# A change to a kernel

A Trainium2 kernel in raw Bass. Each change is traced through the code before it is run; then its result is given, and at the end why.

## The inputs

From the reference program:

~~~python
kernel_name = 'mk_hybrid_d1_jaxref_r8_f1d7cb'
~~~

The reference program's inputs, by name, type and shape:

~~~text
L0_attn_a_hidden_states: float32 [1, 2048, 256]
L0_attn_a_Wq: float32 [256, 384]
L0_attn_a_Wk: float32 [256, 384]
L0_attn_a_Wv: float32 [256, 384]
L0_attn_a_Wa: float32 [256, 6]
L0_attn_a_Wb: float32 [256, 6]
L0_attn_a_Wg: float32 [256, 384]
L0_attn_a_Wo: float32 [384, 256]
L0_attn_a_conv_q: float32 [384, 4]
L0_attn_a_conv_k: float32 [384, 4]
L0_attn_a_conv_v: float32 [384, 4]
L0_attn_a_rms_w: float32 [64]
L0_attn_b_Wq: float32 [256, 256]
L0_attn_b_Wkv: float32 [256, 64]
L0_attn_b_Wk: float32 [64, 256]
L0_attn_b_Wv: float32 [64, 256]
L0_attn_b_Wo: float32 [256, 256]
L0_ffn_gate_up_proj: float32 [8, 352, 256]
L0_ffn_down_proj: float32 [8, 256, 176]
L0_ffn_router_w: float32 [8, 256]
~~~

## The kernel

This version passes the check below. Parts that the changes do not touch are left out, as marked.

~~~python
from contextlib import ExitStack
import numpy as np
import concourse.bass as bass
from concourse import mybir
P = 128
F32 = mybir.dt.float32
F32R = mybir.dt.float32r
BF16 = mybir.dt.bfloat16
I32 = mybir.dt.int32
U32 = mybir.dt.uint32
ALU = mybir.AluOpType
ACT = mybir.ActivationFunctionType
AX = mybir.AxisListType
T, D = 2048, 256
KD = D // P
CH = 512
NCH = T // CH
TPC = CH // P
PAD = 4
EPS = 1e-5
HA, HV, TAPS = 6, 64, 4
# ... lines 22 to 25 left out
SLOT_TILES = 23
HB, HD = 16, 16
LAT = 64
PERSIST = 16
WIN = PERSIST + 2 * P
HG = HB // 2
STK = 3 * HD
# ... lines 33 to 35 left out
def now(it, k=1, n=1):
    return (it + 1) * n + k
def before(it, k=1, n=1):
    return it * n + k
def build(nc, t, out):
    ctx = ExitStack()
    with ctx:
        def sb(name, shape, dt=F32):
            return ctx.enter_context(nc.sbuf_tensor(name, shape, dt))
        def sem(name):
            return ctx.enter_context(nc.semaphore(name))
# ... lines 47 to 51 left out
        xTh = sb("xTh", [P, KD, PAD + T], F32R)
        xTl = sb("xTl", [P, KD, PAD + T], F32R)
        xn = sb("xn", [P, T // P, D])
        stats = sb("stats", [P, TPC, 6])
        meanvar = sb("meanvar", [P, TPC, 2])
        rstd = sb("rstd", [P, TPC])
        vareps = sb("vareps", [P, TPC])
        minus_half = sb("minus_half", [P, 32])
        ident = sb("ident_sb", [P, P])
        bank = [ctx.enter_context(nc.psum_tensor(f"bank{i}", [P, 2, CH], F32)) for i in range(4)]
# ... lines 62 to 65 left out
        def xcols(it, t0=0, n=TPC):
            return x[:, bass.ds(it * (TPC * D) + t0 * D, n * D)]
        class Tail:
            def __init__(self, ph, base=0):
                self.turn0 = 0
                self.base = base
                self.y_ready = early_sem(f"y_ready{ph}")
                self.x_new = early_sem(f"x_new{ph}")
                self.stat_ready = early_sem(f"stat{ph}")
                self.mv_ready = early_sem(f"mv{ph}")
                self.vareps_ready = early_sem(f"vareps{ph}")
                self.rstd_ready = early_sem(f"rstd{ph}")
                self.xn_ready = early_sem(f"xn{ph}")
                self.xT_ready = early_sem(f"xT{ph}")
                self.xh_ready = early_sem(f"xh{ph}")
                self.xl_ready = early_sem(f"xl{ph}")
# ... lines 82 to 112 left out
        def tail_pe(pe, tl, it):
            pe.wait_ge(tl.xn_ready, now(it + tl.turn0, TPC, TPC))
            for k in range(KD):
                for i in range(TPC):
                    last = pe.transpose(psY[:, k, i * P:(i + 1) * P], xn[:, it * TPC + i, k * P:(k + 1) * P], ident[:])
# ... lines 118 to 178 left out
        recurrence(nc, ctx, rec_ctx, rec_wts, x, xn, xTh, xTl, yT, psY, bank, tl, credit, tail_stats_dve, tail_xn_dve, tail_split_dve,
                   tail_pool, tail_pe, tail_act, early_sem, ident, minus_half, m)
        nc.clear_and_free_semaphores(early_sems)
        nc.all_engine_barrier()
        ffn_sems = {}
# ... lines 184 to 191 stand in the diff
def recurrence_weights(nc, ctx, prep, t, sem):
    def sb(name, shape, dt=F32):
        return ctx.enter_context(nc.sbuf_tensor(name, shape, dt))
    wfh, wfl = sb("wfh", [P, KD, TAPS, 2 * P], F32R), sb("wfl", [P, KD, TAPS, 2 * P], F32R)
    wvh, wvl = sb("wvh", [P, KD, VT * P], F32R), sb("wvl", [P, KD, VT * P], F32R)
    wgh, wgl = sb("wgh", [P, KD, GT * P], F32R), sb("wgl", [P, KD, GT * P], F32R)
    woh, wol = sb("woh", [P, GT, D], F32R), sb("wol", [P, GT, D], F32R)
# ... lines 199 to 205 left out
    def pb(name, shape, dt=F32):
        return prep.enter_context(nc.sbuf_tensor(name, shape, dt))
# ... lines 208 to 229 left out
    def load(sp):
        for dst, src in loads:
            sp.dma_start(dst, src).then_inc(a_in, 16)
# ... lines 233 to 245 left out
        for h, l, raw in ((wvh, wvl, wv_raw), (wabh, wabl, wab_raw)):
# ... lines 247 to 265 left out
        for h, l, raw in ((wgh, wgl, wg_raw), (woh, wol, wo_raw)):
# ... lines 267 to 270 left out
def recurrence(nc, octx, ctx, wts, x, xn, xTh, xTl, yT, psY, bank, tl, credit, tail_stats_dve, tail_xn_dve, tail_split_dve,
               tail_pool, tail_pe, tail_act, osem, ident, minus_half, m):
    wfh, wfl, wvh, wvl, wgh, wgl, woh, wol, wabh, wabl, sel, selr, headsum, convv, rmsw, sscale = wts
    with ctx:
        def sb(name, shape, dt=F32):
            return ctx.enter_context(nc.sbuf_tensor(name, shape, dt))
        sem = osem
# ... lines 278 to 328 left out
        with nc.Block() as block:
            @block.tensor
            def _(pe):
                credit(pe, (vg_ready, NVG), (f_ready, 1), (ab_ready, 1), (beta_ready, 1), (alpha_ready, 1),
                       (ss_ready, 1), (rT_ready, 1), (rb_ready, 1), (tl.y_ready, 1), (tl.xT_ready, 1))
                def angles(it, u):
# ... lines 335 to 337 left out
                    for j in range(TAPS):
                        for k in range(KD):
                            cols = bass.ds(it * CH + PAD - TAPS + 1 + j, CH)
                            for wt, xx in ((wfh, xTh), (wfl, xTh), (wfh, xTl)):
                                last = pe.matmul(psV[:, u], wt[:, k, j, u * P:(u + 1) * P], xx[:, k, cols],
# ... lines 343 to 346 left out
                def project(it, dst, wh, wl, c0, c1):
                    n = 0
                    for k in range(KD):
                        cols = bass.ds(it * CH + PAD, CH)
                        for wt, xx in ((wh, xTh), (wl, xTh), (wh, xTl)):
                            last = pe.matmul(dst, wt[:, k, c0:c1], xx[:, k, cols],
# ... lines 353 to 369 left out
                def betas(it):
# ... lines 371 to 374 left out
                    for u in range(UNITS):
                        pe.matmul(psB[:, u], sel[:, 2 + u], sgh[:], start=True, stop=False)
                        last = pe.matmul(psB[:, u], sel[:, 2 + u], sgl[:], start=False, stop=True)
                    last.then_inc(beta_ready, 1)
                def alphas(it):
                    pe.wait_ge(o2_ready, before(it, GT, GT))
                    for u in range(UNITS):
                        pe.matmul(psF[:, u], sel[:, u], sgh[:], start=True, stop=False)
                        last = pe.matmul(psF[:, u], sel[:, u], sgl[:], start=False, stop=True)
                    last.then_inc(alpha_ready, 1)
                def squares(it):
                    for g in range(GT):
                        pe.wait_ge(sq_ready, now(it, g + 1, GT))
                        for i in range(TPC):
                            last = pe.matmul(psB[:, 0, i * HA:(i + 1) * HA], sq[:, g, i * P:(i + 1) * P],
# ... lines 390 to 392 left out
                def rms_transposed(it, ahead):
# ... lines 394 to 396 left out
                    for i in range(TPC):
                        last = pe.transpose(psB[0:HA, 1, i * P:(i + 1) * P], rms[:, i * HA:(i + 1) * HA], ident[:])
                    last.then_inc(rT_ready, 1)
                def rms_spread(it):
                    pe.wait_ge(rl_ready, now(it))
                    for u in range(UNITS):
                        pe.matmul(psF[:, u], selr[0:HA, u], rmsh[:], start=True, stop=False)
                        last = pe.matmul(psF[:, u], selr[0:HA, u], rmsl[:], start=False, stop=True)
# ... lines 405 to 506 left out
            def _(dve):
# ... lines 508 to 525 left out
                def taps(it, j):
                    for i in range(VT):
                        src = vraw[:, i, PAD - TAPS + 1 + j:PAD - TAPS + 1 + j + CH]
# ... lines 529 to 619 left out
class Routed:
    def __init__(self, nc, octx, t, sem):
        def sb(name, shape, dt=F32):
            return octx.enter_context(nc.sbuf_tensor("f_" + name, shape, dt))
# ... lines 624 to 635 left out
        self.both = sb("both", [P, NE, TH], BF16)
# ... lines 637 to 651 left out
        self.small_in, self.w_in = sem("f_small_in"), sem("f_w_in")
# ... lines 653 to 656 left out
        self.y_out = [sem(f"f_y_out{i}") for i in range(YB)]
        self.got = [sem(f"f_got{i}") for i in range(GB)]
        self.mix_done, self.x_new = sem("f_mix"), sem("f_xnew")
        self.st_done, self.mv_done, self.ve_done, self.rstd_done = sem("f_st"), sem("f_mv"), sem("f_ve"), sem("f_rstd")
        self.xn_done, self.xT_done, self.xh_done, self.xl_done = sem("f_xn"), sem("f_xT"), sem("f_xh"), sem("f_xl")
    def load(self, sp, t):
        sp.dma_start(self.r_raw[:], t["wr"].rearrange("(k p) m -> p k m", p=P)).then_inc(self.small_in, 16)
        sp.dma_start(self.t_raw[:], t["tri"]).then_inc(self.small_in, 16)
        sp.dma_start(self.lower[:], t["lower"].broadcast_to([P, NE * NE])).then_inc(self.small_in, 16)
        sp.dma_start(self.tile_index[:], t["tile"]).then_inc(self.small_in, 16)
        for k in range(KD):
            sp.dma_start(self.gu[:, k], t["wgu"][k * P:(k + 1) * P]).then_inc(self.w_in, 16)
        sp.wait_ge(self.prep, 1)
        for h in range(2):
            sp.dma_start(self.xs[h].rearrange("(t p) d -> p t d", p=P),
                         self.zero[:].unsqueeze(1).broadcast_to([P, SLOT_TILES, D])).then_inc(self.filled, 16)
# ... lines 673 to 676 left out
    def prepare(self, dve):
        dve.wait_ge(self.small_in, 64)
        dve.tensor_copy(self.wr[:, :, 0], self.r_raw[:]).then_inc(self.prep, 1)
        dve.tensor_copy(self.tri[:], self.t_raw[:])
# ... lines 681 to 687 stand in the diff
NTH = T // P // 2
NU = 2 * NTH
NG = 2 * SLOT_TILES
TAKEN, RANKED, COPIED, EXPERTS_KNOWN, SLOTS_KNOWN, DIFF_KNOWN, SHARED = 2, 10, 12, 19, 29, 32, 35
def routed(turn, h, n):
    return (2 * turn + h) * SHARED + n
def tile_no(turn, j):
    return turn * NG + j
def unit_no(turn, c):
# ... lines 697 to 705 stand in the diff
            mm = pe.matmul(dst[:, i * 2 * NE:i * 2 * NE + NE], xTl[:, k, cols], m.wr[:, k, 0],
                           start=False, stop=True, skip_group_check=True)
    mm.then_inc(m.lg_ready, 1)
def pe_ranks(pe, m, turn, h, dst):
    pe.wait_ge(m.route, routed(turn, h, RANKED))
    chosen = m.both[:].rearrange("p e i -> p (e i)")
    pe.matmul(dst[:, 0:NE * NTH], m.tri[:], chosen, start=True, stop=True)
    pe.matmul(dst[:, NE * NTH:2 * NE * NTH], m.ones[:], chosen, start=True, stop=True).then_inc(m.pre_ready, 1)
class Routing:
    def __init__(self, dve, m, turn, h):
        self.dve, self.m, self.turn, self.h, self.n = dve, m, turn, h, 0
# ... lines 717 to 720 left out
    def take(self, src):
# ... lines 722 to 754 left out
    def experts(self):
        dve, m = self.dve, self.m
        self.step(dve.tensor_reduce(m.cnt[:], m.tot[:].rearrange("p (e i) -> p e i", e=NE), AX.X, ALU.add))
        self.step(dve.tensor_scalar(m.tiles_e[:], m.cnt[:], P / 2 - 0.5, 1.0 / P, ALU.add, ALU.mult))
        self.step(dve.tensor_scalar(m.tiles_e[:], m.tiles_e[:], MAGIC, -MAGIC, ALU.add, ALU.add))
        self.step(dve.tensor_tensor_scan(m.ends[:], m.ones8[:, 0:NE], m.tiles_e[:], 0.0, ALU.mult, ALU.add))
        self.step(dve.tensor_tensor(m.past[:], m.tile_index[:].unsqueeze(2).broadcast_to([1, SLOT_TILES, NE]),
                                    m.ends[0:1].unsqueeze(1).broadcast_to([1, SLOT_TILES, NE]), ALU.is_ge))
        self.step(dve.tensor_reduce(m.eidf[:], m.past[:], AX.X, ALU.add))
        self.step(dve.tensor_scalar(m.eid[:, self.h], m.eidf[:], NE - 1.0, 2.0 * FH, ALU.min, ALU.mult))
        assert self.n == EXPERTS_KNOWN
# ... lines 766 to 804 left out
def pool_gather(pool, m, back, turn, c):
    h, i, n = c // NTH, c % NTH, unit_no(turn, c)
    if i == 0:
        for r in range(YB):
            pool.wait_ge(m.y_out[r], 16 * uses(tile_no(turn, (h + 1) * SLOT_TILES), r, YB))
    if n >= GB:
        pool.wait_ge(m.x_new, n - GB + 1)
    for e in range(2):
        pool.indirect_dma_start(back[:, n % GB, e], None, m.ys[h],
                                bass.IndirectOffsetOnAxis(m.slots[:, h, e, i:i + 1], 0)).then_inc(m.got[n % GB], 16)
def pool_deviation(pool, m, vareps, meanvar, rstd, minus_half, c):
    pool.wait_ge(m.mv_done, c + 1)
    pool.tensor_scalar(vareps[:, 0:1], meanvar[:, 0, 1:2], EPS, None, ALU.add).then_inc(m.ve_done, 1)
    pool.wait_ge(m.ve_done, c + 1)
    pool.wait_ge(m.xn_done, c)
    pool.tensor_tensor(rstd[:, 0:1], vareps[:, 0:1], minus_half[:, 0:1], ALU.pow).then_inc(m.rstd_done, 1)
def dve_mix(dve, m, back, xblk, turn, c):
    n = unit_no(turn, c)
    dve.wait_ge(m.got[n % GB], 32 * (n // GB + 1))
    dve.scalar_tensor_tensor(xblk(c), back[:, n % GB, 0], m.share[:, 0, c:c + 1], xblk(c), ALU.mult, ALU.add)\
       .then_inc(m.mix_done, 1)
    dve.wait_ge(m.mix_done, n + 1)
    dve.scalar_tensor_tensor(xblk(c), back[:, n % GB, 1], m.share[:, 1, c:c + 1], xblk(c), ALU.mult, ALU.add)\
       .then_inc(m.x_new, 1)
def dve_unit_stats(dve, m, stats, meanvar, xblk, c):
    dve.wait_ge(m.x_new, c + 1)
    dve.bn_stats(stats[:, 0, :], xblk(c)).then_inc(m.st_done, 1)
    dve.wait_ge(m.st_done, c + 1)
    if c > 0:
        dve.wait_ge(m.rstd_done, c)
    dve.bn_aggr(meanvar[:, 0, :], stats[:, 0, :]).then_inc(m.mv_done, 1)
def dve_unit_norm(dve, m, xn, meanvar, rstd, xblk, c):
    dve.wait_ge(m.rstd_done, c + 1)
    dve.tensor_scalar(xn[:, c], xblk(c), meanvar[:, 0, 0:1], rstd[:, 0:1], ALU.subtract, ALU.mult).then_inc(m.xn_done, 1)
def pe_unit_transposed(pe, m, xn, ident, psZ, c, users=1):
    pe.wait_ge(m.xn_done, c + 1)
    if c >= users:
        pe.wait_ge(m.xl_done, c - users + 1)
    for k in range(KD):
        mm = pe.transpose(psZ[:, k * P:(k + 1) * P], xn[:, c, k * P:(k + 1) * P], ident[:])
    mm.then_inc(m.xT_done, 1)
def act_unit_high(act, m, xTh, psZ, c):
    act.wait_ge(m.xT_done, c + 1)
    act.activation(xTh[:, :, c * P:(c + 1) * P], psZ[:, 0:D].rearrange("p (k c) -> p k c", k=KD), ACT.Copy).then_inc(m.xh_done, 1)
def dve_unit_low(dve, m, xTh, xTl, psZ, c):
    dve.wait_ge(m.xh_done, c + 1)
    dve.tensor_tensor(xTl[:, :, c * P:(c + 1) * P], psZ[:, 0:D].rearrange("p (k c) -> p k c", k=KD),
                      xTh[:, :, c * P:(c + 1) * P].bitcast(F32), ALU.subtract).then_inc(m.xl_done, 1)
def experts(nc, m, back, x, xn, xTh, xTl, stats, meanvar, vareps, rstd, minus_half, bank, osem, sems, ident, last,
            at=None, out=None, stored=None):
# ... lines 855 to 859 left out
    ctx = ExitStack()
    def sem(name):
        if name not in sems:
            sems[name] = osem("f_" + name)
        return sems[name]
    with ctx:
        def sb(name, shape, dt=F32):
            return ctx.enter_context(nc.sbuf_tensor(f"f{turn + 1}_{name}", shape, dt))
# ... lines 868 to 875 left out
            at.raw_in(sb("raw", [P, 1152]))
# ... lines 877 to 886 left out
        def xblk(c):
# ... lines 888 to 895 left out
        with nc.Block() as block:
            @block.sync
            def _(sp):
                def load(j):
                    g = tiles(j)
                    sp.wait_ge(m.sent[j // NT], 256 * (turn + 1))
                    if g >= XB:
                        sp.wait_ge(tx_done, g - XB + 1)
                    sp.dma_start(xin[:, g % XB], m.xs[j // NT][j % NT * P:(j % NT + 1) * P]).then_inc(x_in[g % XB], 16)
# ... lines 905 to 1138 left out
def expert_inputs(a):
    gup = np.asarray(a["L0_ffn_gate_up_proj"])
    lower = (np.arange(NE)[None, :] < np.arange(NE)[:, None]).astype(np.float32).reshape(1, -1)
    return {
        "wgu": gup.transpose(2, 0, 1).reshape(D, NE * 2 * FH),
        "wd": np.concatenate([np.asarray(a["L0_ffn_down_proj"]).transpose(2, 0, 1),
                              np.zeros((FH, NE, 2 * FH - D), np.float32)], 2).reshape(FH, NE * 2 * FH),
        "wr": np.asarray(a["L0_ffn_router_w"]).T,
        "lower": lower,
# ... lines 1148 to 1154 stand in the diff
    SLOTS = HB // 2
    NQUAD = SLOTS // 2
    HV1 = HD + 1
    CG = 32
    SCALE = HD ** -0.5
    LEAD = 2
    ctx = ExitStack()
# ... lines 1162 to 1180 stand in the diff
        VP = sb("VP", [P, NQUAD, 4 * CG])
        OT = sb("OT", [P, NQUAD * P])
        prob = sb("prob", [P, 2, 2, 2 * 2 * P])
        pp = sb("pp", [P, 2 * P])
        m = sb("m", [P, 2, SLOTS])
        mp = sb("mp", [P, 2, SLOTS])
        nm = sb("nm", [P, 2, HB])
        nmT = sb("nmT", [HB, 2, P], F32R)
# ... lines 1189 to 1211 stand in the diff
        k_ready, kh_done, kl_done = sem("b_k"), sem("b_kh"), sem("b_kl")
        v_ready, v_done = sem("b_v"), sem("b_vdone")
        q_in, k_in = [sem("b_q_in0"), sem("b_q_in1")], [sem("b_k_in0"), sem("b_k_in1")]
# ... lines 1215 to 1225 left out
        xn_done, xT_ready, xh_done, xl_done = sem("b_xn"), sem("b_xT"), sem("b_xh"), sem("b_xl")
        def quad(n, u):
            return NQUAD * n + u
        def halves(n):
            return 96 * (n // 2 + 1)
        def ring(n):
            return slice((n % RING) * P, (n % RING + 1) * P)
        def ring2(hc):
            return slice((2 * hc % RING) * P, (2 * hc % RING + 2) * P)
        def xblk(b):
            return x[:, b * D:(b + 1) * D]
        NSTEP = NQUAD + 1
        PERIODS = NB + 4
        PROJ = {}
        for hc in range(1, NHC):
            PROJ[2 * hc - 2, 0] = ("lat", hc)
# ... lines 1242 to 1255 stand in the diff
                        sp.wait_ge(q_pads, 2)
                    if hc >= 3:
                        sp.wait_ge(t_ready, quad(2 * hc - 5, NQUAD))
                    for half in range(2):
                        for blk, src in enumerate((qh, ql, qh)):
                            rows = slice(64 * half + HD * blk, 64 * half + HD * blk + HD)
                            sp.dma_start(QS[rows, :, ring2(hc)].bitcast(F32),
                                         src[64 * half:64 * half + 64].bitcast(F32)).then_inc(q_in[hc % 2], 16)
                def stack_k(hc):
                    sp.wait_ge(kl_done, hc + 1)
                    if hc == 0:
                        sp.wait_ge(k_pads, 2)
                    if hc >= 3:
                        sp.wait_ge(t_ready, quad(2 * hc - 4, NQUAD))
                    for half in range(2):
                        for blk, src in enumerate((kh, kh, kl)):
                            rows = slice(64 * half + HD * blk, 64 * half + HD * blk + HD)
                            sp.dma_start(KS[rows, :, ring2(hc)].bitcast(F32),
                                         src[64 * half:64 * half + 64].bitcast(F32)).then_inc(k_in[hc % 2], 16)
                def max_rows(n):
                    sp.wait_ge(nmt_done, n + 1)
                    for half in range(2):
                        row = 64 * half + 3 * HD
                        sp.dma_start(QS[row:row + 1, :, ring(n)].bitcast(F32),
                                     nmT[half * SLOTS:(half + 1) * SLOTS, n % 2].bitcast(F32)).then_inc(nm_in[n % 2], 16)
# ... lines 1281 to 1284 left out
                for i in range(HB // 2):
                    c = i % 4 * CG
                    sp.dma_start(VP[i * PERSIST:(i + 1) * PERSIST, i // 4:NQUAD:2, c:c + HV1],
                                 V[0:PERSIST, 0].rearrange("p (g i) d -> p g i d", g=2)[:, :, i]).then_inc(vp_in, 16)
                for n in range(PERIODS):
                    if 0 <= n - 1 < NB:
                        max_rows(n - 1)
                    hc = n // 2 + 1
                    if hc < NHC and n % 2 == 0:
                        stack_q(hc)
# ... lines 1295 to 1303 stand in the diff
                    r = 64 * half
                    pool.tensor_copy(KP[r:r + STK, :, half * PERSIST:(half + 1) * PERSIST],
                                     KS[r:r + STK, :, 0:PERSIST]).then_inc(kp_done, 1)
                    for i in range(NQUAD):
                        c = (2 * i + half) * PERSIST
                        pool.tensor_copy(KPT[r:r + STK + 1].rearrange("p (g i) c -> p g i c", g=2)[:, :, i, c:c + PERSIST],
                                         KS[r:r + STK + 1].rearrange("p (g i) c -> p g i c", g=2)[:, :, i, 0:PERSIST])\
# ... lines 1311 to 1316 stand in the diff
                    pool.tensor_tensor(rstd[:, 0:1], vareps[:, 0:1], minus_half[:, 0:1], ALU.pow).then_inc(rstd_done, 1)
                def keep(b, u):
                    pool.wait_ge(e_done, quad(b, u + 1))
                    halves_of = prob[:, quad(b, u) % 2].rearrange("p h (i w k) -> p (h i) w k", i=2, w=2)
# ... lines 1321 to 1325 left out
                for n in range(PERIODS):
                    b = n - LEAD
                    for u in range(NSTEP):
                        if 0 <= b < NB and u >= 1:
# ... lines 1330 to 1335 stand in the diff
                    n = 0
                    for k in range(KD):
                        for w, xx in ((wh, xTh), (wl, xTh), (wh, xTl)):
                            mm = pe.matmul(dst, w[name][:, k, c0:c1], xx[:, k, hc * 2 * P:(hc + 1) * 2 * P],
# ... lines 1340 to 1342 left out
                def task(what, hc):
                    if what == "lat":
                        if hc == 0:
                            pe.wait_ge(wl_done, 1)
                        else:
# ... lines 1348 to 1353 stand in the diff
                            pe.wait_ge(wl_done, 2)
                        pe.wait_ge(latl_done, hc + 1)
                        if hc >= 2:
                            pe.wait_ge(nmt_done, 2 * hc - 2)
                        for g in range(KD):
                            mm = project(psJ[:, g * 2 * P:(g + 1) * 2 * P], "bq", g * P, (g + 1) * P, hc)
                        mm.then_inc(q_ready, 1)
                    elif what == "k":
                        if hc == 0:
                            pe.wait_ge(wl_done, 3)
                        pe.wait_ge(ql_done, hc + 1)
                        if 2 * hc - 2 >= 4:
                            pe.wait_ge(xl_done, 2 * hc - 5)
                        for g in range(KD):
                            for n, (w, z) in enumerate(((wh, lath), (wl, lath), (wh, latl))):
                                mm = pe.matmul(psJ[:, g * 2 * P:(g + 1) * 2 * P], w["bk"][:, g * P:(g + 1) * P], z[:],
                                               start=n == 0, stop=n == 2)
                        mm.then_inc(k_ready, 1)
                    else:
                        if hc == 0:
                            pe.wait_ge(wl_done, 4)
# ... lines 1375 to 1382 left out
                def scores(n, u):
# ... lines 1384 to 1396 left out
                    for i in range(2):
                        for half in range(2):
                            rows = slice(64 * half, 64 * half + STK)
# ... lines 1400 to 1423 left out
                def transposed(b, u):
# ... lines 1425 to 1431 left out
                    for i in range(2):
                        for w in range(2):
                            if b == 0 and w == 0:
                                continue
                            for half in range(2):
                                rows = slice(64 * half, 64 * half + 64)
# ... lines 1438 to 1452 left out
                def values_persist(b):
                    if b == 0:
                        pe.wait_ge(pp_zero, 1)
                        pe.wait_ge(vp_in, 16 * HB // 2)
# ... lines 1457 to 1464 left out
                def values(b, u):
# ... lines 1466 to 1468 left out
                    for w in range(2):
                        if b == 0 and w == 0:
                            continue
                        for i in range(2):
                            for half in range(2):
                                j = 2 * i + half
                                c = (2 * i + w) * P
                                mm = pe.matmul(psO[CG * j:CG * j + HV1, u * P:(u + 1) * P], V[:, (b - 1 + w) % RING, 4 * u + j],
                                               prob[:, quad(b, u) % 2, half, c:c + P],
                                               start=False, stop=True, skip_group_check=True)
# ... lines 1479 to 1485 stand in the diff
                    mm.then_inc(o_ready, 1)
                def max_transposed(n):
                    pe.wait_ge(nm_done, n + 1)
                    if n % 2 == 1 and n // 2 + 2 <= NHC - 1:
                        pe.wait_ge(latl_done, n // 2 + 3)
                    elif n % 2 == 0 and n // 2 + 1 <= NHC - 1:
                        pe.wait_ge(kl_done, n // 2 + 2)
                    elif n >= 4:
                        pe.wait_ge(xl_done, n - 3)
                    pe.transpose(psJ[0:HB, 0:P], nm[:, n % 2], ident[:]).then_inc(mt_ready, 1)
                def out_transposed(b):
# ... lines 1497 to 1499 left out
                    for k in range(KD):
                        mm = pe.transpose(psY[:, k * P:(k + 1) * P], on[:, k * P:(k + 1) * P], ident[:])
                    mm.then_inc(oT_ready, 1)
                def project_out(b):
                    pe.wait_ge(ol_done, b + 1)
                    if b == 0:
                        pe.wait_ge(wl_done, 5)
# ... lines 1507 to 1512 left out
                def tail_transposed(b):
                    pe.wait_ge(xn_done, b + 1)
# ... lines 1515 to 1525 left out
                for n in range(PERIODS):
                    b = n - LEAD
                    for u in range(NSTEP):
# ... lines 1529 to 1542 left out
                        if u == 0 and 0 <= b - 1 < NB:
                            values(b - 1, NQUAD - 1)
# ... lines 1545 to 1550 left out
                        if (n, u) in PROJ:
                            task(*PROJ[n, u])
                        if u == 1 and 0 <= n - 1 < NB:
                            max_transposed(n - 1)
                        if u == 3 and 0 <= n - 3 < NB:
# ... lines 1556 to 1561 stand in the diff
                    if what == "lat":
                        act.wait_ge(lat_ready, hc + 1)
                        if hc > 0:
                            act.wait_ge(v_ready, hc)
                        act.activation(lath[:], psJ[0:LAT, 0:2 * P], ACT.Copy).then_inc(lath_done, 1)
                    elif what == "q":
                        act.wait_ge(q_ready, hc + 1)
                        if hc > 0:
                            act.wait_ge(q_in[(hc - 1) % 2], halves(hc - 1))
                        act.activation(qh[:].rearrange("p k c -> p (k c)"), psJ, ACT.Copy).then_inc(qh_done, 1)
                    elif what == "k":
                        act.wait_ge(k_ready, hc + 1)
                        if hc > 0:
                            act.wait_ge(k_in[(hc - 1) % 2], halves(hc - 1))
                        act.activation(kh[:].rearrange("p k c -> p (k c)"), psJ, ACT.Copy).then_inc(kh_done, 1)
                    else:
                        act.wait_ge(v_ready, hc + 1)
                        if hc == 0:
                            act.wait_ge(v_ones, 1)
                        if hc >= 3:
                            act.wait_ge(pv_done, quad(2 * hc - 4, NQUAD))
                        r = 2 * hc % RING
                        act.activation(V[:, r:r + 2, :, 0:HD],
                                       psJ.rearrange("p (j h d) -> p j h d", j=2, d=HD), ACT.Copy).then_inc(v_done, 1)
                def expo(b, u):
# ... lines 1587 to 1589 left out
                    dst = prob[:, quad(b, u) % 2]
# ... lines 1591 to 1600 left out
                def values_out(b):
                    act.wait_ge(pv_done, quad(b, NQUAD))
                    if b > 0:
                        act.wait_ge(o_ready, b)
                    act.activation(OT[:], psO, ACT.Copy).then_inc(ot_done, 1)
                def max_out(n):
# ... lines 1607 to 1609 left out
                    act.activation(nmT[:, n % 2], psJ[0:HB, 0:P], ACT.Copy).then_inc(nmt_done, 1)
                def out_high(b):
                    act.wait_ge(oT_ready, b + 1)
                    if b > 0:
                        act.wait_ge(y_ready, b)
                    act.activation(oTh[:].rearrange("p k c -> p (k c)"), psY[:, 0:D], ACT.Copy).then_inc(oh_done, 1)
                def tail_high(b):
# ... lines 1617 to 1625 stand in the diff
                for n in range(PERIODS):
                    b = n - LEAD
                    for u in range(NSTEP):
                        if 0 <= b < NB:
# ... lines 1630 to 1635 left out
                        if (n, u) in PROJ:
                            task(*PROJ[n, u])
                        if u == 1 and 0 <= n - 1 < NB:
                            max_out(n - 1)
                        if u == 3 and 0 <= n - 3 < NB:
# ... lines 1641 to 1646 stand in the diff
                    if what == "lat":
                        dve.wait_ge(lath_done, hc + 1)
                        dve.tensor_tensor(latl[:], psJ[0:LAT, 0:2 * P], lath[:].bitcast(F32), ALU.subtract).then_inc(latl_done, 1)
                    elif what == "q":
                        dve.wait_ge(qh_done, hc + 1)
                        dve.tensor_tensor(ql[:].rearrange("p k c -> p (k c)"), psJ,
                                          qh[:].rearrange("p k c -> p (k c)").bitcast(F32), ALU.subtract).then_inc(ql_done, 1)
                    elif what == "k":
                        dve.wait_ge(kh_done, hc + 1)
                        dve.tensor_tensor(kl[:].rearrange("p k c -> p (k c)"), psJ,
                                          kh[:].rearrange("p k c -> p (k c)").bitcast(F32), ALU.subtract).then_inc(kl_done, 1)
# ... lines 1658 to 1665 left out
                def maxima_persist(n):
                    if n >= 2:
                        dve.wait_ge(mt_ready, n - 1)
                    if n == 0:
                        dve.wait_ge(m_done, quad(0, NQUAD))
# ... lines 1671 to 1679 left out
                def normalize(b):
# ... lines 1681 to 1685 left out
                    dve.tensor_tensor(on[:].rearrange("p (h d) -> p h d", d=HD), o_heads[:, :, 0:HD],
                                      rinv[:].unsqueeze(2).broadcast_to([P, HB, HD]), ALU.mult).then_inc(on_done, 1)
                def out_low(b):
                    dve.wait_ge(oh_done, b + 1)
                    dve.tensor_tensor(oTl[:].rearrange("p k c -> p (k c)"), psY[:, 0:D],
                                      oTh[:].rearrange("p k c -> p (k c)").bitcast(F32), ALU.subtract).then_inc(ol_done, 1)
                def add_and_stats(b):
                    dve.wait_ge(y_ready, b + 1)
                    dve.tensor_tensor(xblk(b), psY[:, D:2 * D], xblk(b), ALU.add).then_inc(x_new, 1)
                    dve.wait_ge(x_new, b + 1)
                    dve.bn_stats(stats[:, 0, :], xblk(b)).then_inc(st_done, 1)
# ... lines 1697 to 1699 left out
                    dve.bn_aggr(meanvar[:, 0, :], stats[:, 0, :]).then_inc(mv_done, 1)
                def tail_norm(b):
# ... lines 1702 to 1704 left out
                    dve.tensor_scalar(xn[:, b, :], xblk(b), meanvar[:, 0, 0:1], rstd[:, 0:1], ALU.subtract, ALU.mult)\
                       .then_inc(xn_done, 1)
                def tail_low(b):
# ... lines 1708 to 1730 stand in the diff
                        if n < NB:
                            if u < NQUAD:
                                maxima(n, u)
                            else:
                                maxima_persist(n)
                        if (n, u) in PROJ:
                            task(*PROJ[n, u])
# ... lines 1738 to 1742 left out
                            if 0 <= n - 4 < NB:
                                tail_norm(n - 4)
                        if u == 3 and 0 <= n - 4 < NB:
# ... lines 1746 to 1751 stand in the diff
    mask = np.stack([np.where(r > c, 0.0, MASKED), np.where(r <= c, 0.0, MASKED)], 1)
    order = np.arange(D).reshape(D // 64, 4, HD).transpose(0, 2, 1).reshape(-1)
    heads = [g_ * 8 + half * 4 + j for j in range(4) for g_ in range(2) for half in range(2)]
    byslot = np.concatenate([np.arange(h * HD, (h + 1) * HD) for h in heads])
    return {"bq": g("Wq")[:, order], "bkv": g("Wkv"), "bk": g("Wk")[:, order], "bv": g("Wv")[:, byslot],
            "bo": g("Wo")[byslot],
            "bmask": mask.astype(np.float32), "blater": (c > r).astype(np.int32)}
def kernel(**inputs):
# ... lines 1760 to 1763 left out
    t = {n[3:]: nc.dram_tensor(n, v.shape, mybir.dt.from_np(v.dtype), kind="ExternalInput").ap()
         for n, v in arrays.items()}
    out = nc.dram_tensor("out_dram", (T, D), F32, kind="ExternalOutput").ap()
# ... lines 1767 to 1769 left out
~~~

## The check

Each version is built for the chip and then run in the instruction-level simulator with its race detector on. The run must end, and the outputs must be finite and agree with the reference within bounds. A version can fail by a data race, a semaphore race, a deadlock, NaN or inf, wrong values, a read of memory that it has not written, or a refusal by the build. The simulator fills memory that was never written with NaN and refuses most reads of bytes that still belong to an earlier tile.

## Change 1, to the kernel above

~~~diff
--- before.py
+++ after.py
@@ -184,8 +184,10 @@
         stored = sem("stored")
         back = sb("back", [P, GB, 2, D])
         common = (x, xn, xTh, xTl, stats, meanvar, vareps, rstd, minus_half, bank, sem)
-        experts(nc, m, back, *common, ffn_sems, ident, last=False)
-        attention(nc, t, m, *common, ident)
+        with ExitStack() as at_ctx:
+            at = AttentionConstants(nc, at_ctx, t, sem)
+            experts(nc, m, back, *common, ffn_sems, ident, last=False, at=at)
+            attention(nc, at, m, back, *common, ident)
         experts(nc, m, back, *common, ffn_sems, ident, last=True, out=out, stored=stored)
 def heads_of_tile(u):
     return [p // 32 if u == 0 else 4 + (p % 64) // 32 for p in range(P)]
@@ -681,7 +683,7 @@
         dve.wait_ge(self.prep, 4)
         dve.tensor_tensor(self.wr[:, :, 1], self.r_raw[:], self.wr[:, :, 0].bitcast(F32), ALU.subtract)
 HOIST = (False, False)
-SPREAD_COMBINE = False
+SPREAD_COMBINE = True
 RANKS_AT, SHARES_AT = 3, 8
 WEIGHT_STEPS = (9, 10, 11, 12, 15)
 YB, GB = 3, 3
@@ -697,9 +699,9 @@
     return turn * NU + c
 def uses(n, i, ring):
     return (n - 1 - i) // ring + 1 if n > i else 0
-def pe_logits(pe, m, xTh, xTl, h, dst, skip=0):
+def pe_logits(pe, m, xTh, xTl, h, dst):
     for i in range(NTH):
-        cols = slice(skip + (h * NTH + i) * P, skip + (h * NTH + i + 1) * P)
+        cols = slice((h * NTH + i) * P, (h * NTH + i + 1) * P)
         for k in range(KD):
             pe.matmul(dst[:, i * 2 * NE:(i + 1) * 2 * NE], xTh[:, k, cols], m.wr[:, k].rearrange("p a e -> p (a e)"),
                       start=k == 0, stop=True, skip_group_check=True)
@@ -1148,7 +1150,61 @@
         "tri": np.triu(np.ones((P, P), np.float32), 1),
         "tile": np.arange(SLOT_TILES, dtype=np.float32).reshape(1, -1),
     }
-def attention(nc, t, routing, x, xn, xTh, xTl, stats, meanvar, vareps, rstd, minus_half, bank, sem, ident):
+class AttentionConstants:
+    names = ("bkv", "bq", "bk", "bv", "bo")
+    def __init__(self, nc, ctx, t, osem):
+        def sb(name, shape, dt=F32):
+            return ctx.enter_context(nc.sbuf_tensor("b_" + name, shape, dt))
+        def sem(name):
+            return osem("b_" + name)
+        shapes = {"bkv": [P, KD, LAT], "bq": [P, KD, D], "bk": [LAT, D], "bv": [LAT, D], "bo": [P, KD, D]}
+        self.src = t
+        self.wh = {n: sb(n + "h", shapes[n], F32R) for n in self.names}
+        self.wl = {n: sb(n + "l", shapes[n], F32R) for n in self.names}
+        self.maskf = sb("maskf", [P, 2, P])
+        self.maskT = sb("maskT", [P, 2, P], BF16)
+        self.eye = sb("eye", [P, P], BF16)
+        self.eye8 = sb("eye8", [P, HB // 2, PERSIST], BF16)
+        self.later = sb("later", [P, P], I32)
+        self.QS, self.KS = sb("QS", [P, HB // 2, 6 * P], F32R), sb("KS", [P, HB // 2, 6 * P], F32R)
+        self.w_in = {n: sem("in_" + n) for n in self.names}
+        self.mask_in, self.wh_done, self.wl_done = sem("mask_in"), sem("wh"), sem("wl")
+        self.q_pads, self.k_pads, self.masks_done = sem("q_pads"), sem("k_pads"), sem("masks")
+    def raw_in(self, flat):
+        self.raw = {"bkv": flat[:, 0:128].rearrange("p (k c) -> p k c", k=KD),
+                    "bq": flat[:, 128:640].rearrange("p (k c) -> p k c", k=KD),
+                    "bk": flat[0:LAT, 640:896], "bv": flat[0:LAT, 896:1152],
+                    "bo": flat[:, 128:640].rearrange("p (k c) -> p k c", k=KD)}
+    def load(self, sp):
+        for n in self.names[:-1]:
+            src = self.src[n].rearrange("(k p) m -> p k m", p=P) if n in ("bq", "bkv") else self.src[n]
+            sp.dma_start(self.raw[n], src).then_inc(self.w_in[n], 16)
+        sp.dma_start(self.maskf[:], self.src["bmask"]).then_inc(self.mask_in, 16)
+        sp.dma_start(self.later[:], self.src["blater"]).then_inc(self.mask_in, 16)
+    def load_last(self, sp):
+        sp.wait_ge(self.wl_done, 2)
+        sp.dma_start(self.raw["bo"], self.src["bo"].rearrange("(k p) m -> p k m", p=P)).then_inc(self.w_in["bo"], 16)
+    def weight_high(self, act, i):
+        n = self.names[i]
+        act.wait_ge(self.w_in[n], 16)
+        act.activation(self.wh[n][:], self.raw[n], ACT.Copy).then_inc(self.wh_done, 1)
+    def weight_low(self, dve, i):
+        n = self.names[i]
+        dve.wait_ge(self.wh_done, i + 1)
+        dve.tensor_tensor(self.wl[n][:], self.raw[n], self.wh[n][:].bitcast(F32), ALU.subtract).then_inc(self.wl_done, 1)
+    def constants(self, dve, ident):
+        dve.wait_ge(self.mask_in, 32)
+        dve.tensor_copy(self.maskT[:], self.maskf[:]).then_inc(self.masks_done, 1)
+        dve.tensor_copy(self.eye[:], ident[:]).then_inc(self.masks_done, 1)
+        dve.tensor_copy(self.eye8[:], ident[:, 0:PERSIST].unsqueeze(1).broadcast_to([P, HB // 2, PERSIST])).then_inc(self.masks_done, 1)
+    def pads(self, pool):
+        for rows in (slice(32, 64), slice(96, 128)):
+            pool.memset(self.KS[rows].bitcast(F32), 1.0).then_inc(self.k_pads, 1)
+        for rows in (slice(32, 64), slice(96, 128)):
+            pool.memset(self.QS[rows].bitcast(F32), 0.0).then_inc(self.q_pads, 1)
+        pool.wait_ge(self.k_pads, 2)
+        pool.wait_ge(self.q_pads, 2)
+def attention(nc, at, routing, back, x, xn, xTh, xTl, stats, meanvar, vareps, rstd, minus_half, bank, sem, ident):
     NB = T // P
     NHC = NB // 2
     RING = 6
@@ -1162,19 +1218,11 @@
     with ctx:
         def sb(name, shape, dt=F32):
             return ctx.enter_context(nc.sbuf_tensor("b_" + name, shape, dt))
-        shapes = {"bkv": [P, KD, LAT], "bq": [P, KD, D], "bk": [LAT, D], "bv": [LAT, D], "bo": [P, KD, D]}
-        wh = {n: sb(n + "h", shapes[n], F32R) for n in shapes}
-        wl = {n: sb(n + "l", shapes[n], F32R) for n in shapes}
-        maskf = sb("maskf", [P, 2, P])
-        maskT = sb("maskT", [P, 2, P], BF16)
-        eye = sb("eye", [P, P], BF16)
-        eye8 = sb("eye8", [P, HB // 2, PERSIST], BF16)
-        later = sb("later", [P, P], I32)
+        wh, wl, maskT, eye, eye8, later, QS, KS = at.wh, at.wl, at.maskT, at.eye, at.eye8, at.later, at.QS, at.KS
+        wl_done, masks_done, q_pads, k_pads = at.wl_done, at.masks_done, at.q_pads, at.k_pads
         lath, latl = sb("lath", [LAT, 2 * P], F32R), sb("latl", [LAT, 2 * P], F32R)
         qh, ql = sb("qh", [P, KD, 2 * P], F32R), sb("ql", [P, KD, 2 * P], F32R)
         kh, kl = sb("kh", [P, KD, 2 * P], F32R), sb("kl", [P, KD, 2 * P], F32R)
-        QS = sb("QS", [P, SLOTS, RING * P], F32R)
-        KS = sb("KS", [P, SLOTS, RING * P], F32R)
         KP = sb("KP", [P, SLOTS, 2 * PERSIST], F32R)
         KPT = sb("KPT", [P, SLOTS, P], F32R)
         V = sb("V", [P, RING, HB, HV1])
@@ -1189,23 +1237,13 @@
         rinv = sb("rinv", [P, HB])
         on = sb("on", [P, D])
         oTh, oTl = sb("oTh", [P, KD, P], F32R), sb("oTl", [P, KD, P], F32R)
-        flat = prob[:].rearrange("p a b c -> p (a b c)")
-        raw = {"bkv": flat[:, 0:128].rearrange("p (k c) -> p k c", k=KD),
-               "bq": flat[:, 128:640].rearrange("p (k c) -> p k c", k=KD),
-               "bk": flat[0:LAT, 640:896], "bv": flat[0:LAT, 896:1152],
-               "bo": flat[:, 1152:1664].rearrange("p (k c) -> p k c", k=KD)}
         psS, psT = bank[0], bank[1]
         psO, psJ = bank[2][:, 0], bank[2][:, 1]
         psY, psX = bank[3][:, 0], bank[3][:, 1]
         own_s = psS[:].rearrange("p h (i w k) -> p h i w k", i=2, w=2)
         own_t = psT[:].rearrange("p h (i w k) -> p h i w k", i=2, w=2)
         o_heads = psX.rearrange("p (h s) -> p h s", s=CG)
-        w_in = {n: sem("b_in_" + n) for n in shapes}
-        mask_in = sem("b_mask_in")
-        wh_done, wl_done = sem("b_wh"), sem("b_wl")
-        q_pads, k_pads = sem("b_q_pads"), sem("b_k_pads")
         v_ones, kp_zero, vp_zero = sem("b_v_ones"), sem("b_kp_zero"), sem("b_vp_zero")
-        masks_done = sem("b_masks")
         kp_done, vp_in = sem("b_kp"), sem("b_vp_in")
         lat_ready, lath_done, latl_done = sem("b_lat"), sem("b_lath"), sem("b_latl")
         q_ready, qh_done, ql_done = sem("b_q"), sem("b_qh"), sem("b_ql")
@@ -1242,14 +1280,15 @@
             PROJ[2 * hc - 2, 2] = ("q", hc)
             PROJ[2 * hc - 2, 4] = ("k", hc)
             PROJ[2 * hc - 1, 2] = ("v", hc)
+        def step_of(s):
+            return s // NSTEP, s % NSTEP
+        UNIT = {step_of(2 + i): NTH + i for i in range(NTH)}
+        UNIT_NORM = {step_of(3 + i): NTH + i for i in range(NTH)}
+        UNIT_TURNED = {step_of(4 + i): NTH + i for i in range(NTH)}
+        UNIT_LOW = {step_of(5 + i): NTH + i for i in range(NTH)}
         with nc.Block() as block:
             @block.sync
             def _(sp):
-                for n in shapes:
-                    sp.dma_start(raw[n], t[n].rearrange("(k p) m -> p k m", p=P) if n in ("bq", "bkv", "bo") else t[n])\
-                      .then_inc(w_in[n], 16)
-                sp.dma_start(maskf[:], t["bmask"]).then_inc(mask_in, 16)
-                sp.dma_start(later[:], t["blater"]).then_inc(mask_in, 16)
                 def stack_q(hc):
                     sp.wait_ge(ql_done, hc + 1)
                     if hc == 0:
@@ -1295,9 +1334,11 @@
                         stack_k(hc)
             @block.gpsimd
             def _(pool):
-                pool.memset(QS[32:64].bitcast(F32), 0.0).then_inc(q_pads, 1)
-                pool.memset(KS[32:64].bitcast(F32), 1.0).then_inc(k_pads, 1)
-                pool.memset(KS[96:128].bitcast(F32), 1.0).then_inc(k_pads, 1)
+                pool.memset(V[:], 1.0).then_inc(v_ones, 1)
+                for c in range(NTH, NTH + GB - 1):
+                    pool_gather(pool, routing, back, 0, c)
+                pool.memset(KP[:].bitcast(F32), 0.0).then_inc(kp_zero, 1)
+                pool.memset(KPT[:].bitcast(F32), 0.0).then_inc(kp_zero, 1)
                 pool.wait_ge(k_in[0], 96)
                 pool.wait_ge(kp_zero, 2)
                 for half in range(2):
@@ -1311,6 +1352,8 @@
                             .then_inc(kp_done, 1)
                 def rstd_of(b):
                     pool.wait_ge(mv_done, b + 1)
+                    if b == 0:
+                        pool.wait_ge(routing.xn_done, NU)
                     pool.tensor_scalar(vareps[:, 0:1], meanvar[:, 0, 1:2], EPS, None, ALU.add).then_inc(ve_done, 1)
                     pool.wait_ge(ve_done, b + 1)
                     pool.wait_ge(xn_done, b)
@@ -1330,6 +1373,11 @@
                             keep(b, u - 1)
                         if u == 1 and 0 <= n - 4 < NB:
                             rstd_of(n - 4)
+                        if (n, u) in UNIT:
+                            c = UNIT[n, u]
+                            if c + GB - 1 < NU:
+                                pool_gather(pool, routing, back, 0, c + GB - 1)
+                            pool_deviation(pool, routing, vareps, meanvar, rstd, minus_half, c)
             @block.tensor
             def _(pe):
                 def project(dst, name, c0, c1, hc):
@@ -1348,6 +1396,8 @@
                             pe.wait_ge(v_done, hc)
                         if 2 * hc - 2 >= 5:
                             pe.wait_ge(xl_done, 2 * hc - 6)
+                        if hc == NHC // 2:
+                            pe.wait_ge(routing.xl_done, NU)
                         project(psJ[0:LAT, 0:2 * P], "bkv", 0, LAT, hc).then_inc(lat_ready, 1)
                     elif what == "q":
                         if hc == 0:
@@ -1479,7 +1529,9 @@
                     mm.then_inc(pv_done, 1)
                 def values_back(b):
                     pe.wait_ge(ot_done, b + 1)
-                    if b > 0:
+                    if b == 0:
+                        pe.wait_ge(routing.xl_done, NU)
+                    else:
                         pe.wait_ge(on_done, b)
                     for u in range(NQUAD):
                         mm = pe.transpose(psX[:, u * P:(u + 1) * P], OT[:, u * P:(u + 1) * P], ident[:])
@@ -1556,6 +1608,9 @@
                             out_transposed(n - 3)
                         if u == 3 and 0 <= n - 4 < NB:
                             tail_transposed(n - 4)
+                        if (n, u) in UNIT_TURNED:
+                            c = UNIT_TURNED[n, u]
+                            pe_unit_transposed(pe, routing, xn, ident, bank[3][:, c % 2], c, users=2)
             @block.scalar
             def _(act):
                 def task(what, hc):
@@ -1617,9 +1672,6 @@
                     act.wait_ge(xT_ready, b + 1)
                     act.activation(xTh[:, :, b * P:(b + 1) * P], psJ[:, 0:D].rearrange("p (k c) -> p k c", k=KD), ACT.Copy)\
                        .then_inc(xh_done, 1)
-                for i, n in enumerate(shapes):
-                    act.wait_ge(w_in[n], 16)
-                    act.activation(wh[n][:], raw[n], ACT.Copy).then_inc(wh_done, 1)
                 for what in ("lat", "q", "k", "v"):
                     task(what, 0)
                 act.wait_ge(wl_done, 5)
@@ -1641,6 +1693,9 @@
                             out_high(n - 3)
                         if u == 3 and 0 <= n - 4 < NB:
                             tail_high(n - 4)
+                        if (n, u) in UNIT_TURNED:
+                            c = UNIT_TURNED[n, u]
+                            act_unit_high(act, routing, xTh, bank[3][:, c % 2], c)
             @block.vector
             def _(dve):
                 def task(what, hc):
@@ -1708,23 +1763,12 @@
                     dve.wait_ge(xh_done, b + 1)
                     dve.tensor_tensor(xTl[:, :, b * P:(b + 1) * P], psJ[:, 0:D].rearrange("p (k c) -> p k c", k=KD),
                                       xTh[:, :, b * P:(b + 1) * P].bitcast(F32), ALU.subtract).then_inc(xl_done, 1)
-                dve.memset(QS[96:128].bitcast(F32), 0.0).then_inc(q_pads, 1)
-                for i, n in enumerate(shapes):
-                    dve.wait_ge(wh_done, i + 1)
-                    dve.tensor_tensor(wl[n][:], raw[n], wh[n][:].bitcast(F32), ALU.subtract).then_inc(wl_done, 1)
-                    if n == "bq":
-                        task("lat", 0)
-                task("q", 0)
-                task("k", 0)
-                dve.memset(V[:], 1.0).then_inc(v_ones, 1)
-                dve.memset(KP[:].bitcast(F32), 0.0).then_inc(kp_zero, 1)
-                dve.memset(KPT[:].bitcast(F32), 0.0).then_inc(kp_zero, 1)
+                for what in ("lat", "q", "k"):
+                    task(what, 0)
+                for r in range(YB):
+                    dve.wait_ge(routing.y_out[r], 16 * uses(tile_no(0, NG), r, YB))
                 dve.memset(VP[:], 0.0).then_inc(vp_zero, 1)
                 dve.memset(pp[:], 0.0).then_inc(pp_zero, 1)
-                dve.wait_ge(mask_in, 32)
-                dve.tensor_copy(maskT[:], maskf[:]).then_inc(masks_done, 1)
-                dve.tensor_copy(eye[:], ident[:]).then_inc(masks_done, 1)
-                dve.tensor_copy(eye8[:], ident[:, 0:PERSIST].unsqueeze(1).broadcast_to([P, HB // 2, PERSIST])).then_inc(masks_done, 1)
                 for n in range(PERIODS):
                     b = n - LEAD
                     for u in range(NSTEP):
@@ -1746,6 +1790,14 @@
                             tail_low(n - 4)
                         if u == 4 and 0 <= n - 3 < NB:
                             out_low(n - 3)
+                        if (n, u) in UNIT_LOW:
+                            c = UNIT_LOW[n, u]
+                            dve_unit_low(dve, routing, xTh, xTl, bank[3][:, c % 2], c)
+                        if (n, u) in UNIT_NORM:
+                            dve_unit_norm(dve, routing, xn, meanvar, rstd, xblk, UNIT_NORM[n, u])
+                        if (n, u) in UNIT:
+                            dve_mix(dve, routing, back, xblk, 0, UNIT[n, u])
+                            dve_unit_stats(dve, routing, stats, meanvar, xblk, UNIT[n, u])
 def attention_inputs(a):
     g = lambda n: np.asarray(a["L0_attn_b_" + n])
     r, c = np.arange(P)[:, None], np.arange(P)[None, :]
~~~

### Trace

1. Hunks in order.
 - `build`: `AttentionConstants` is allocated around the first `experts` and `attention`. `at` goes to both, `back` to attention.
 - `SPREAD_COMBINE` becomes True.
 - `pe_logits` loses `skip`.
 - The new class holds wh/wl, the masks, `later`, QS, KS, their semaphores, loads and pads.
 - `attention` aliases these and drops its own buffers, the raw view over `prob`, and its semaphores.
 - Four dictionaries UNIT, UNIT_NORM, UNIT_TURNED and UNIT_LOW are added.
 - SP loses its loads. Pool memsets V, KP and KPT, issues gathers, and gains a wait in `rstd_of`.
 - PE gains two waits on `routing.xl_done` and the unit transposes.
 - ACT loses the weight casts and gains unit highs.
 - DVE loses the weights and masks, waits on `y_out`, and gains low, norm, mix and stats.

2. Constants. `experts` already has `at=None` and calls `at.raw_in(sb("raw", [P, 1152]))`. The slices are 0:128, 128:640, 640:896 and 896:1152, so they fit. "bo" reuses 128:640, which held "bq". `load_last` waits `wl_done` 2, reached after the low parts of bkv and bq; each low part waits on its high part, so both readers of raw bq are finished. The calls to `load`, `weight_high`, `constants` and `pads` lie in left-out lines of `experts`. Attention still waits `wl_done` 1 to 5, and pads count 2 and 2 as before (two memsets each). The old DVE memset of QS[96:128] is now the second Pool memset of QS. Partition starts 32 and 96 with 32 rows are the ones used before.

3. Names. The class makes "b_in_bkv", "b_mask_in", "b_wh" and so on; the same names are deleted from attention, so none is made twice. QS and KS are [P, 8, 768], equal to SLOTS and RING*P. They now live through `experts`, with about 64 KiB of constants plus 4.5 KiB raw. The rest of the space sum sits in left-out lines and cannot be formed.

4. `skip`. The default was 0, so a caller without it sees the same columns. Does a caller pass it? The printed lines show none; the remaining calls are left out, and `HOIST` is (False, False).

5. Schedule. NQUAD = 4, NSTEP = 5, NTH = 8. UNIT maps steps 2..9 to c = 8..15; NORM uses steps 3..10, TURNED 4..11, LOW 5..12. The last is (2, 2), inside PERIODS = 20.

6. Gathers. Before the loop Pool issues c = 8 and 9; at UNIT c it issues c+2 while below 16, so 10..15 follow. For c = 8, i = 0 and Pool waits every `y_out[r]` for 46 tiles: uses are 16, 15, 15, giving 256, 240, 240. Slot 8%3 = 2 needs `got[2]` at 96; units 2, 5, 8 each add 32, exactly 96. For c = 10, slot 1 was last read by unit 7, and the wait is `x_new` 8. Unit 15 needs `got[0]` at 192: units 0,3,6,9,12,15 give 192. Two DMAs share one semaphore, but only the full total is awaited, and the next gather on that slot follows the mix that consumed it.

7. Does the DVE/Pool pair deadlock? Step 2: DVE mixes 8, `mv_done` 9; Pool deviation 8 needs `mv_done` 9 and `xn_done` 8 from `experts`. Step 3: DVE does norm 8 (`xn_done` 9), then mix and stats 9, whose `bn_aggr` needs `rstd_done` 9. Pool then needs `mv_done` 10 and `xn_done` 9. Pool's gather 11 needs `x_new` 9 from step 2. Each wait points to an earlier step or earlier in the same one. NORM precedes UNIT in DVE's code, and UNIT's wait on `x_new` precedes its `bn_aggr`, so meanvar is read for c before c+1 overwrites it.

8. PE, ACT, DVE. Step 4: PE transposes 8 into bank[3][:, 0], needing `xn_done` 9 and `xl_done` 7. ACT follows in step 4, DVE low in step 5. Step 6: PE unit 10 needs `xl_done` 9, made at DVE step 5. Step 11: unit 15 needs 14, made by unit 13's low at step 10. The two halves are separate 2 KiB banks; ACT is ordered by `xT_done`, DVE by `xh_done`, PE by `xl_done`, so no pair meets in one bank. The Trainium skill's PSUM page treats any two engines in one bank and quadrant as a collision, so these chains matter, and they close it.

9. First attention use of bank 3. `values_back(0)` writes psX after `xl_done` 16. `out_transposed(0)` uses psY later, with its input `on` coming from that psX through `normalize`. Both come after the last low.

10. Inputs of projection. hc = 0..3 reads blocks 0..7, finished in `experts`. hc = 4 reads 8 and 9 at (6, 0) and waits `xl_done` NU = 16; later hc follow on PE. `latl`, k and v read the projected result only; q reads xTh and xTl too, after lat of the same hc on PE. That closes the moved xTh and xTl reads.

11. Shared small buffers. `rstd_of(0)` waits `routing.xn_done` 16 before touching vareps and rstd. DVE reaches attention's `bn_aggr` after norm 15, which waited `rstd_done` 16, so Pool's read of meanvar is done. xn[:, 0] is rewritten at n = 4, long after the units.

12. Freed memory. With the combine spread, can y stores from `experts` be in flight when attention starts? DVE's new `y_out` wait before `memset(VP[:], 0.0)` suggests so. KP and KPT follow Pool's gather 8, which waits the same counts. `expo` writes prob after `m_done` from DVE, past its wait. Written before any such wait are lath/latl (1 KiB each), qh, ql, kh, kl (2 KiB each), and V (6528 bytes), by Pool's first line `pool.memset(V[:], 1.0)`.

13. Whether V or those ten KiB overlie the staging tile of the y stores depends on allocations in left-out lines of `experts`. V lies at 15360..21888 bytes past the start of attention's buffers. The printed lines do not put a y tile there, so this stays possible and unproven.

14. V ordering. ACT waits `v_ones` 1 before its first V write, so columns 16 keep 1.0. KP copies wait `kp_zero` 2; Pool itself made both, and the wait covers cross-core order. `kp_done` is unchanged. VP's DMA is governed by left-out waits on `vp_zero`, which keeps its count.

15. Weighing. All semaphore counts, slots and bank chains traced here close. The riskiest new access is Pool's memset of V ahead of the `y_out` wait; no printed line makes it collide, and the neighbouring memsets are placed after the wait on purpose. Next is the unit use of bank 3, closed by `pe.wait_ge(routing.xl_done, NU)` in `values_back`. The forecast is a pass, with a data race over freed buffers the chief alternative.

Verdict before the run: it passes the check (chance of passing: 66 in 100).

### Result

The version failed with a data race.

~~~text
RaceCondition: Serialization hazard (Pool instruction with Q7 core 4 reading SBUF partitions 64-79 then Pool instruction with Q7 core 0 reading SBUF partitions 64-79): the earlier instruction completes at semaphore $132 >= 96 and engine Pool has only waited for $132 >= 64 when the current instruction issues; two Q7 cores both reading, or both writing, the same 16 SBUF partitions at the same time can corrupt data and hang the Pool engine (seen on trn2 hardware). Make the Pool engine wait for the earlier instruction's completion before it issues the current one.
Earlier instruction:
I-5280 :  PL DMACopy out=[dt.float32@back_set+1280:[[1536, 128], [1, 256]]] in=[dt.float32@ys1_set:[[256, 2944], [1, 256]], dt.uint32@f_slots_set+24:[[32, 128], [1, 1]], R[Pool_last_index_5278]] queue=qPoolDynamic mode=Copy oob_is_err=True cce_op=AluOpType.bypass single_packet=False ant_dge_precooked=False  update:S[f_got2]+=16
Current instruction:
I-5297 :  PL TensorCopy out=[dt.float32r@b_KP_set+16400:[[256, 48], [32, 8], [1, 16]]] in=[dt.float32r@b_KS_set+393216:[[6144, 48], [768, 8], [1, 16]]]  update:S[b_kp]++1
~~~

## Trying a fix

The message pairs the gather for unit 8, second copy (`f_got2`, back offset 1280), with the first KP copy of half 1. The gather reads `slots` on all 128 partitions, so core 4 reads partitions 64-79. The copy starts at r = 64, so core 0 reads those partitions. Pool has waited `f_got2` for 64, not 96. The added `for c in range(NTH, NTH + GB - 1)` gathers set it off; `kp_zero` says nothing of them. Unit 9 on `got[0]`, due at 128, has the same slip. So has the reverse order: at (0, 2) gather 10 follows the KPT copies with no wait on `kp_done`, whose full count is 2 * (1 + 4) = 10. Waits on both sides of the copies keep the gathers early and the `y_out` wait ahead of the KP memset. The V memset's completion is also made explicit.

~~~diff
--- before.py
+++ after.py
@@ -1340,4 +1340,7 @@
                 pool.memset(KP[:].bitcast(F32), 0.0).then_inc(kp_zero, 1)
                 pool.memset(KPT[:].bitcast(F32), 0.0).then_inc(kp_zero, 1)
+                pool.wait_ge(v_ones, 1)
+                for c in range(NTH, NTH + GB - 1):
+                    pool.wait_ge(routing.got[c % GB], 32 * (c // GB + 1))
                 pool.wait_ge(k_in[0], 96)
                 pool.wait_ge(kp_zero, 2)
@@ -1351,4 +1354,5 @@
                                          KS[r:r + STK + 1].rearrange("p (g i) c -> p g i c", g=2)[:, :, i, 0:PERSIST])\
                             .then_inc(kp_done, 1)
+                pool.wait_ge(kp_done, 2 * (1 + NQUAD))
                 def rstd_of(b):
                     pool.wait_ge(mv_done, b + 1)
~~~

The waits are `got[2]` 96 and `got[0]` 128, the totals the mixes of units 8 and 9 await, and `kp_done` 10 before gather 10. All increments they count come from earlier Pool instructions, so no cycle arises. Later printed gathers are followed by full-partition work, with cores on their own partitions. What remains is a fault that the first one hid: the V memset or the early projections over freed bytes, or a core clash in a left-out Pool line. Chance of passing: 77 in 100.

The patched version passed the check.

The pass confirms the two edits together. The `got` waits cure the reported pair; the `kp_done` wait orders the copies before later Pool work, and the `v_ones` wait is surplus, since `kp_zero` 2 already implies that memset. No hunk ran alone, so the runs do not show that the `kp_done` wait was needed; that rests on the printed code. Nothing ran on a chip. "the first KP copy of half 1" is wrong: each half has one `KP` copy. The patch gives up overlap of these copies with the early gathers and later Pool work.

## Why change 1 failed

The deciding rule, two Q7 cores reading or both writing the same 16 partitions, comes from the message. The Trainium skill's GPSIMD page adds that consecutive Pool instructions are no barrier. Before the change no gathers preceded these copies in attention's Pool stream.

A run on the chip could be harmed: the message says that such a pair can corrupt data and hang the Pool engine on trn2.

The trace in hindsight. Step 14 went wrong: "KP copies wait `kp_zero` 2; Pool itself made both, and the wait covers cross-core order." It checked the memsets against the copies and stopped there, although the new `pool_gather(pool, routing, back, 0, c)` stands between V's memset and KP's. Step 6 followed `got` only to DVE's mix and slot reuse, not to Pool's own next instructions.

The printed code showed it: `r = 64 * half` stands below the gathers with no `got` wait between. The copies' later neighbours were not tested either. Step 15 therefore misjudged the risk: it called the memset of V the riskiest new access and forecast a pass.

Recounted, the `uses` values and V's 15360..21888 hold. The fear in steps 12 and 13 about V over freed memory was not borne out in the check: the patched version keeps that memset ahead of the `y_out` wait and passed.

To carry over. When instructions are added to a Pool stream, check them against each Pool instruction, earlier or later, from which no completion wait separates them. The cores of a Pool compute instruction are counted from the start partition of its operand. Where two different cores would then both read, or both write, the same 16 partitions, Pool must know the first instruction complete before it issues the second, by a wait that implies it (as `kp_zero` 2 does for V's memset) or an explicit drain; a different start alone does not require one.
